# A change to a kernel

A Trainium2 kernel in raw Bass. Each change is traced through the code before it is run; then its result is given, and at the end why.

## The inputs

From the reference program:

~~~python
kernel_name = 'mk_conv_seq_d2_conv_nchw256_12f591'
~~~

The reference program's inputs, by name, type and shape:

~~~text
x: float32 [32, 256, 56, 56]
L0_conv_u: float32 [256, 256]
L0_conv_clampVal: float32 [256]
L1_conv_w_conv1: float32 [256, 256]
L1_conv_g1: float32 [256]
L1_conv_b1: float32 [256]
L1_conv_w_dr: float32 [128, 256]
L1_conv_b_dr: float32 [128]
L1_conv_g_dr: float32 [128]
L1_conv_be_dr: float32 [128]
L1_conv_g_row: float32 [128]
L1_conv_be_row: float32 [128]
L1_conv_w_row: float32 [128, 4, 128]
L1_conv_b_row: float32 [512]
L1_conv_w_fc: float32 [256, 512]
L1_conv_b_fc: float32 [256]
~~~

## The kernel

This version passes the check below. Parts that the changes do not touch are left out, as marked.

~~~python
from contextlib import ExitStack
import concourse.bass as bass
from concourse import mybir
from concourse.alu_op_type import AluOpType as ALU
ACT = mybir.ActivationFunctionType
F32 = mybir.dt.float32
F32R = mybir.dt.float32r
F16 = mybir.dt.float16
U8 = mybir.dt.uint8
AX_X = mybir.AxisListType.X
AX_XY = mybir.AxisListType.XY
P = 128
BANK = 512
BN = 1.0 / (1.0 + 1e-5) ** 0.5
LEVELS = 255.0
HALF = 128.0
TOP = 2.0 ** 15
LIFT = 2.0 ** 14
TINY = 1e-20
def wait_from(eng, semaphore, value):
    if not (isinstance(value, int) and value <= 0):
        eng.wait_ge(semaphore, value)
def layer_kernel(nc, x, u, clamp, w1, g1, b1, wdr, b_dr, g_dr, be_dr, g_row, be_row,
                 w_row, b_row, w_fc, b_fc, out):
    N, C, HH, WW = x.shape
    M = HH * WW
    K = C // P
    J = w_row.shape[1]
    RES = 4
    NL = N - RES
# ... lines 31 to 33 left out
    p0_dram = nc.dram_tensor("p0_scratch", [N, K, P, M], F32, kind="Internal").ap()
    p0_v = p0_dram.rearrange("n k p m -> n p k m")
    with ExitStack() as ctx:
        def sb(name, shape, dt=F32, stack=ctx):
            return stack.enter_context(nc.sbuf_tensor(name, shape, dt))
        def ps(name, shape, stack):
            return stack.enter_context(nc.psum_tensor(name, shape, F32))
        def sem(name):
            return ctx.enter_context(nc.semaphore(name))
        u_sb = sb("u_sb", [P, K, C])
        w1_sb = sb("w1_sb", [P, K, C])
        wdr_sb = sb("wdr_sb", [P, C])
        wrow_sb = sb("wrow_sb", [P, J, P])
        wfc_sb = sb("wfc_sb", [P, K, J * P])
        cv = sb("cv", [P, K])
        ncv = sb("ncv", [P, K])
        g1_sb = sb("g1_sb", [P, K])
        b1_sb = sb("b1_sb", [P, K])
        bfc_sb = sb("bfc_sb", [P, K])
        bdr_sb = sb("bdr_sb", [P, 1])
        gdr_sb = sb("gdr_sb", [P, 1])
        bedr_sb = sb("bedr_sb", [P, 1])
        grow_sb = sb("grow_sb", [P, 1])
        berow_sb = sb("berow_sb", [P, 1])
        brow_sb = sb("brow_sb", [P, J])
        ident = sb("ident", [P, P])
        ones = sb("ones", [P, P])
        mn = sb("mn", [P, K])
        inv = sb("inv", [P, K])
        rconst = sb("rconst", [P, J])
        bd = sb("bd", [P, 1])
        PARTS = 4
        qsum = sb("qsum", [P, K, N + PARTS - 1])
        G = BANK // P
# ... lines 68 to 90 left out
        lo = sb("lo", [P, K])
        qa = sb("qa", [P, K])
# ... lines 93 to 96 left out
        SUBS = 4
        S = M // SUBS
        SC = S // 2
        assert M % (2 * SUBS) == 0 and SC <= BANK
        PER = NL // RES
        assert PER * RES == NL
        p_res = sb("p_res", [P, RES, K, M])
        q_rest = p_res[:, 0].rearrange("p k m -> p (k m)").bitcast(U8).rearrange("p (r k m) -> p r k m", r=4, k=K)
        def q_kept(i):
            if isinstance(i, int) and i == 0:
                return q_first[:]
            return q_rest[:, bass.ds(i, 1)].rearrange("p r k m -> p (r k) m")
        stats = ExitStack()
        xsum = sb("xsum", [P, K, N * SUBS], stack=stats)
        pmax = sb("pmax", [P, K, N * SUBS], stack=stats)
        pmin = sb("pmin", [P, K, N * SUBS], stack=stats)
        TILES = 2 * K
        PAIRS = NL // 2
        EARLY = TILES - 1
        early = sb("early", [P, EARLY, M], stack=stats)
        assert SUBS == TILES and SUBS * S == M
        x_loaded = [sem(f"x_loaded{k}") for k in range(SUBS)]
        p_loaded = [sem(f"p_loaded{t}") for t in range(TILES)]
        p_stored = [sem(f"p_stored{k}") for k in range(SUBS)]
        u_split, relu_done, high_done, split_done = (sem("u_split"), sem("relu_done"), sem("high_done"),
                                                     sem("split_done"))
        mm_done, psum_read, p_ready = sem("mm_done"), sem("psum_read"), sem("p_ready")
        scaled = sem("scaled")
        with ExitStack() as a:
            xs = early[:, 1:3].rearrange("p t m -> p (t m)").rearrange("p (u k s) -> p u k s", u=SUBS, k=K)
            xh = sb("xh", [P, 2, K, S], F32R, stack=a)
            xl = sb("xl", [P, 2, K, S], F32R, stack=a)
            po_low = early[:, 0].rearrange("p (b k s) -> p b k s", b=2, k=K)
            po_late = late[:, 0:2 * K * S].rearrange("p (b k s) -> p b k s", b=2, k=K)
            po = [po_low[:, 0], po_low[:, 1], po_late[:, 0], po_late[:, 1]]
            uh = sb("uh", [P, K, C], F32R, stack=a)
            ul = sb("ul", [P, K, C], F32R, stack=a)
            assert SUBS == len(po)
            pp = ps("pp", [P, 2, K, 2, BANK], a)
            block = a.enter_context(nc.Block())
            def p_psum(k, m):
                return pp[:, k % 2, m, :, 0:SC]
            @block.sync
            def _(sp):
                sp.dma_start(u_sb[:], u.rearrange("(k p) j -> p k j", p=P)).then_inc(u_loaded, 16)
                for k in range(SUBS):
                    sp.dma_start(xs[:, k], x_v[0, :, :, k * S:(k + 1) * S]).then_inc(x_loaded[k], 16)
                for dst, src in [
                    (w1_sb[:], w1.rearrange("(k p) o -> p k o", p=P)), (wdr_sb[:], wdr),
                    (wrow_sb[:], w_row), (wfc_sb[:], w_fc.rearrange("(k p) n -> p k n", p=P)),
                    (brow_sb[:], b_row.rearrange("(p j) -> p j", j=J)),
                ]:
                    sp.dma_start(dst, src).then_inc(params_loaded, 16)
                for dst, src in [(cv, clamp), (g1_sb, g1), (b1_sb, b1), (bfc_sb, b_fc)]:
                    for k in range(K):
                        sp.dma_start(dst[:, k:k + 1], src[k * P:(k + 1) * P].rearrange("(p o) -> p o", o=1)
                                     ).then_inc(params_loaded, 16)
                for dst, src in [(bdr_sb, b_dr), (gdr_sb, g_dr), (bedr_sb, be_dr), (grow_sb, g_row),
                                 (berow_sb, be_row)]:
                    sp.dma_start(dst[:], src.rearrange("(p o) -> p o", o=1)).then_inc(params_loaded, 16)
                def load(n, turn, k):
                    sp.wait_ge(split_done, SUBS * (turn - 1) + k + 1)
                    sp.dma_start(xs[:, k], x_v[n, :, :, k * S:(k + 1) * S]).then_inc(x_loaded[k], 16)
                def store(n, k):
                    sp.wait_ge(p_ready, SUBS * n + k + 1)
                    sp.dma_start(p0_v[n, :, :, k * S:(k + 1) * S], po[k]).then_inc(p_stored[k], 16)
                def load_and_store(n_load, n_store, turn, first=False):
                    for k in range(SUBS):
                        load(n_load, turn, k)
                        if k > 0:
                            store(n_store, k - 1)
                        elif not first:
                            store(n_store - 1, SUBS - 1)
                def group(r, more):
                    load_and_store(PER * r + 1, PER * r, (PER + 1) * r + 1, first=True)
                    with sp.Fori(1, PER - 1) as s:
                        load_and_store(PER * r + s + 1, PER * r + s, (PER + 1) * r + s + 1)
                    load_and_store(NL + r, PER * r + PER - 1, (PER + 1) * r + PER)
                    if more:
                        load(PER * r + PER, (PER + 1) * r + PER + 1, 0)
                    store(PER * r + PER - 1, SUBS - 1)
                    if more:
                        for k in range(1, SUBS):
                            load(PER * r + PER, (PER + 1) * r + PER + 1, k)
                with sp.Fori(0, RES - 1) as r:
                    group(r, True)
                group(RES - 1, False)
                def load_p(t):
                    sp.dma_start(early[:, t], p0_dram[t // K, t % K]).then_inc(p_loaded[t], 16)
                for k in range(SUBS):
                    sp.wait_ge(p_stored[k], 16 * NL + 16)
                load_p(0)
                sp.wait_ge(split_done, SUBS * (N - 1) + 2)
                load_p(1)
                sp.wait_ge(split_done, SUBS * N)
                load_p(2)
            @block.scalar
            def _(act):
                def sample(i):
                    for k in range(SUBS):
                        g = SUBS * i + k
                        act.wait_ge(x_loaded[k], 16 * (i + 1))
                        for m in range(K):
                            last = nc.scalar.activation(xs[:, k, m], xs[:, k, m], ACT.Relu,
                                                        accum_out=xsum[:, m, bass.ds(g, 1)])
                        last.then_inc(relu_done, 1)
                        wait_from(act, mm_done, K * (g - 1))
                        act.wait_ge(relu_done, g + 1)
                        nc.scalar.activation(xh[:, k % 2], xs[:, k], ACT.Copy).then_inc(high_done, 1)
                sample(0)
                with act.Fori(1, N) as i:
                    sample(i)
                for k in range(SUBS):
                    act.wait_ge(p_stored[k], 16 * NL + 16)
                act.wait_ge(params_loaded, 16 * (5 + 4 * K + 5))
                nc.scalar.activation(g1_sb[:], g1_sb[:], ACT.Copy, scale=BN)
                nc.scalar.activation(grow_sb[:], grow_sb[:], ACT.Copy, scale=BN / M)
                nc.scalar.activation(ncv[:], cv[:], ACT.Copy, scale=-1.0)
                for j in range(J):
                    nc.scalar.activation(wfc_t[:, j, 0, :], wrow_sb[:, j, :], ACT.Copy, scale=berow_sb[:, 0:1],
                                         accum_out=rconst[:, j:j + 1])
                nc.scalar.activation(gdr_sb[:], gdr_sb[:], ACT.Copy, scale=BN).then_inc(act_step, 1)
                act.wait_ge(act_step, 1)
                for k in range(K):
                    nc.scalar.activation(w1_sb[:, k], w1_sb[:, k], ACT.Copy, scale=g1_sb[:, k:k + 1])
                for j in range(J):
                    nc.scalar.activation(rconst[:, j:j + 1], rconst[:, j:j + 1], ACT.Identity,
                                         bias=brow_sb[:, j:j + 1])
                nc.scalar.activation(wdr_sb[:], wdr_sb[:], ACT.Copy, scale=gdr_sb[:, 0:1])
                nc.scalar.activation(bd[:], bdr_sb[:], ACT.Identity, scale=gdr_sb[:, 0:1],
                                     bias=bedr_sb[:, 0:1]).then_inc(scaled, 1)
            @block.gpsimd
            def _(pool):
                nc.gpsimd.memset(ones[:], 1.0)
                nc.gpsimd.memset(qsum[:, :, N:], 0.0)
                nc.gpsimd.memset(ident[:], 0.0).then_inc(consts_set, 1)
                pool.wait_ge(consts_set, 1)
                nc.gpsimd.affine_select(out=ident[:], in_=ident[:], compare_op=ALU.not_equal, fill=1.0, base=0,
                                        pattern=[[-1, P]], channel_multiplier=1).then_inc(consts_set, 1)
                def sample(i):
                    for k in range(SUBS):
                        g = SUBS * i + k
                        pool.wait_ge(high_done, g + 1)
                        wait_from(pool, mm_done, K * (g - 1))
                        nc.gpsimd.tensor_tensor(xl[:, k % 2], xs[:, k], xh[:, k % 2].bitcast(F32),
                                                ALU.subtract).then_inc(split_done, 1)
                sample(0)
                with pool.Fori(1, N) as i:
                    sample(i)
            @block.tensor
            def _(pe):
                pe.wait_ge(u_split, 2)
                def sample(i):
                    for k in range(SUBS):
                        g = SUBS * i + k
                        def multiply(m, parts, first, final):
                            for n, (lhs, rhs) in enumerate(parts):
                                for c in range(2):
                                    last = nc.tensor.matmul(
                                        pp[:, k % 2, m, c, 0:SC], lhs, rhs[:, c * SC:(c + 1) * SC],
                                        start=first and n == 0, stop=final and n == len(parts) - 1)
                            return last
                        pe.wait_ge(high_done, g + 1)
                        for m in range(K):
                            wait_from(pe, psum_read, K * (g - 2) + m + 1)
                            multiply(m, [(uw[:, kk, m * P:(m + 1) * P], xh[:, k % 2, kk])
                                         for kk in range(K) for uw in (uh, ul)], True, False)
                        pe.wait_ge(split_done, g + 1)
                        for m in range(K):
                            multiply(m, [(uh[:, kk, m * P:(m + 1) * P], xl[:, k % 2, kk])
                                         for kk in range(K)], False, True).then_inc(mm_done, 1)
                sample(0)
                with pe.Fori(1, N) as i:
                    sample(i)
            @block.vector
            def _(dve):
                dve.wait_ge(u_loaded, 16)
                nc.vector.tensor_copy(uh[:], u_sb[:]).then_inc(u_split, 1)
                dve.wait_ge(u_split, 1)
                nc.vector.tensor_tensor(ul[:], u_sb[:], uh[:].bitcast(F32), ALU.subtract).then_inc(u_split, 1)
                def evacuate(g, k, target, last):
                    for m in range(K):
                        dve.wait_ge(mm_done, K * g + m + 1)
                        copy = nc.vector.tensor_scalar(target(m), p_psum(k, m), 0.0, None, ALU.add, ALU.max,
                                                       accum_out=pmax[:, m, bass.ds(g, 1)])
                        if m == K - 1 and last is not None:
                            copy.then_inc(last, 1)
                        nc.vector.tensor_reduce(pmin[:, m, bass.ds(g, 1)], p_psum(k, m), AX_XY,
                                                ALU.min).then_inc(psum_read, 1)
                def stored_sample(n, turn):
                    for k in range(SUBS):
                        dve.wait_ge(p_stored[k], 16 * n + 16)
                        evacuate(SUBS * turn + k, k,
                                 lambda m: po[k][:, m].rearrange("p (c s) -> p c s", c=2), p_ready)
                def resident_sample(r, turn):
                    for k in range(SUBS):
                        evacuate(SUBS * turn + k, k,
                                 lambda m: p_res[:, bass.ds(r, 1), m, k * S:(k + 1) * S].rearrange(
                                     "p o (c s) -> p (o c) s", c=2), None)
                for k in range(SUBS):
                    dve.sem_inc(p_stored[k], 16)
                with dve.Fori(0, RES) as r:
                    with dve.Fori(0, PER) as s:
                        stored_sample(PER * r + s, (PER + 1) * r + s)
                    resident_sample(r, (PER + 1) * r + PER)
        mean_done, shift_done = sem("mean_done"), sem("shift_done")
        res_quantised, res_summed = sem("res_quantised"), sem("res_summed")
        quantised, summed, parts_summed = sem("quantised"), sem("summed"), sem("parts_summed")
        part_loaded = [sem(f"part_loaded{n}") for n in range(PARTS)]
        def part(n):
            return slice(n * M // PARTS, (n + 1) * M // PARTS)
        turned, turned_read = sem("turned"), sem("turned_read")
        scaled_w, scaled_v, abs_done = sem("scaled_w"), sem("scaled_v"), sem("abs_done")
        sums_done, parts_made, weights_done = sem("sums_done"), sem("parts_made"), sem("weights_done")
        rows_made, rows_spread = sem("rows_made"), sem("rows_spread")
        tiles_in_all = -(-M // P)
        CH = -(-M // BANK)
# ... lines 314 to 316 left out
        MADE = 2
        Y_PLACES = [(i, t) for i in range(6, PAIRS) for t in ((0, 2) if i <= 2 * RES else (0, 1, 2))][1:]
        ORDER = [*range(RES - MADE, RES), *range(RES - MADE)]
        def columns(c):
            return slice(starts[c], starts[c] + widths[c])
        q_halved, y_made, y_kept = sem("q_halved"), sem("y_made"), sem("y_kept")
        with ExitStack() as b:
            q16 = sb("q16", [P, 2, K, BANK], F16, stack=b)
            late_tile = sb("late_tile", [P, M], stack=b)
            pt = [early[:, t] for t in range(EARLY)] + [late_tile[:]]
            qt = sb("qt", [P, TILES, M], U8, stack=b)
            hi = sb("hi", [P, K], stack=b)
            same = sb("same", [P, K], stack=b)
            ud32, w32, v32 = u_t, w1u_t, wdrg_t
            absw, absv = w1_sb, wdr_sb[:].rearrange("p (k o) -> p k o", k=K)
            absu = u_sb
            diags = wfc_sb[:, 0, 0:3 * P].rearrange("p (n c) -> p n c", n=3)
            row_diags = wfc_sb[:, 1].rearrange("p (n c) -> p n c", n=2 * K)
            scaled_u = u_sb
            shift_ps = ps("shift_ps", [P, BANK], b)
            spread_ps = ps("spread_ps", [P, BANK], b)
            shift, sum_w, plain_bh, sum_v, sum_u = (shift_ps[:, n * K:(n + 1) * K] for n in range(5))
            u_ps = ps("u_ps", [P, K, C], b)
            w1_ps = ps("w1_ps", [P, K, C], b)
            w1u_ps = ps("w1u_ps", [P, K, C], b)
            wdr_ps = ps("wdr_ps", [P, BANK], b)
            wfc_ps = ps("wfc_ps", [P, J, K, P], b)
            rows_ps = u_ps
            early_y = wfc_ps.rearrange("p j k o -> p (j k o)").rearrange("p (m w) -> p m w", m=K)
            block = b.enter_context(nc.Block())
            @block.sync
            def _(sp):
                sp.dma_start(pt[EARLY], p0_dram[EARLY // K, EARLY % K]).then_inc(p_loaded[EARLY], 16)
                with sp.Fori(0, NL - 4, 2) as n:
                    for t in range(TILES):
                        sp.wait_ge(quantised, K * n + t + 1)
                        sp.dma_start(pt[t], p0_dram[n + 2 + t // K, t % K]).then_inc(p_loaded[t], 16)
                for t in range(TILES):
                    sp.wait_ge(quantised, K * (NL - 4) + t + 1)
                    if t < TILES - 1:
                        sp.dma_start(pt[t], p0_dram[NL - 2 + t // K, t % K]).then_inc(p_loaded[t], 16)
                for n in range(PARTS):
                    sp.dma_start(pt[TILES - 1][:, part(n)], p0_dram[NL - 1, K - 1, :, part(n)]
                                 ).then_inc(part_loaded[n], 16)
            @block.tensor
            def _(pe):
                pe.wait_ge(scaled, 1)
                for k in range(K):
                    for m in range(K):
                        nc.tensor.transpose(w1_ps[:, m, k * P:(k + 1) * P], w1_sb[:, k, m * P:(m + 1) * P],
                                            ident[:])
                        nc.tensor.transpose(u_ps[:, m, k * P:(k + 1) * P], u_sb[:, k, m * P:(m + 1) * P],
                                            ident[:])
                for m in range(K):
                    last = nc.tensor.transpose(wdr_ps[:, m * P:(m + 1) * P], wdr_sb[:, m * P:(m + 1) * P],
                                               ident[:])
                last.then_inc(turned, 1)
                pe.wait_ge(mean_done, 1)
                for m in range(K):
                    for k in range(K):
                        last = nc.tensor.matmul(shift[:, m:m + 1], u_sb[:, k, m * P:(m + 1) * P],
                                                mn[:, k:k + 1], start=k == 0, stop=k == K - 1)
                last.then_inc(shift_done, 1)
                for j in range(J):
                    for k in range(K):
                        last = nc.tensor.transpose(
                            wfc_ps[:, j, k, :], wfc_sb[:, k].rearrange("o (c j) -> o j c", j=J)[:, j], ident[:])
                last.then_inc(turned, 1)
                pe.wait_ge(turned_read, 1)
                for m in range(K):
                    for k in range(K):
                        last = nc.tensor.matmul(w1u_ps[:, m, :], u_sb[:, k, m * P:(m + 1) * P], w1g_t[:, k],
# ... lines 389 to 423 left out
            def _(act):
                act.wait_ge(turned, 1)
                nc.scalar.activation(w1g_t[:], w1_ps[:], ACT.Copy).then_inc(turned_read, 1)
                nc.scalar.activation(u_t[:], u_ps[:], ACT.Copy)
                nc.scalar.activation(wdrg_t[:], wdr_ps[:, 0:K * P].rearrange("p (k o) -> p k o", k=K), ACT.Copy)
                act.wait_ge(turned, 2)
                nc.scalar.activation(wfc_t[:], wfc_ps[:], ACT.Copy)
                def resident_tile(i, h):
                    act.wait_ge(res_quantised, K * i + h + 1)
                    tile = q_kept(i)[:, h]
                    nc.scalar.activation(tile, tile, ACT.Copy,
                                         accum_out=qsum[:, h, bass.ds(i + NL, 1)]).then_inc(res_summed, 1)
                def two_samples(p):
                    for t in range(TILES):
                        act.wait_ge(quantised, TILES * p + t + 1)
                        nc.scalar.activation(qt[:, t], qt[:, t], ACT.Copy,
                                             accum_out=qsum[:, t % K, bass.ds(2 * p + t // K, 1)]
                                             ).then_inc(summed, 1)
                def last_samples(p):
                    for t in range(TILES - 1):
                        act.wait_ge(quantised, TILES * p + t + 1)
                        nc.scalar.activation(qt[:, t], qt[:, t], ACT.Copy,
                                             accum_out=qsum[:, t % K, 2 * p + t // K:2 * p + t // K + 1]
                                             ).then_inc(summed, 1)
                    for n in range(PARTS - 2):
                        act.wait_ge(quantised, TILES * p + TILES + n)
                        column = NL - 1 if n == 0 else N + n - 1
                        nc.scalar.activation(qt[:, TILES - 1, part(n)], qt[:, TILES - 1, part(n)], ACT.Copy,
                                             accum_out=qsum[:, K - 1, column:column + 1]).then_inc(summed, 1)
                def round_of_pairs(i):
                    for h in range(2):
                        resident_tile(i, h)
                        two_samples(2 * i + h + 1)
                act.wait_ge(turned, 3)
                nc.scalar.activation(w1u_t[:], w1u_ps[:], ACT.Copy).then_inc(turned_read, 1)
                two_samples(0)
                act.wait_ge(scaled_w, 1)
                nc.scalar.activation(absu[:], ud32[:], ACT.Abs)
                nc.scalar.activation(absw[:], w32[:], ACT.Abs).then_inc(abs_done, 1)
                resident_tile(0, 0)
                two_samples(1)
                resident_tile(0, 1)
                two_samples(2)
                act.wait_ge(scaled_v, 1)
                nc.scalar.activation(absv, v32[:], ACT.Abs).then_inc(abs_done, 1)
                for i in range(1, RES):
                    round_of_pairs(i)
                with act.Fori(2 * RES + 1, PAIRS - 1) as p:
                    two_samples(p)
                last_samples(PAIRS - 1)
            @block.vector
            def _(dve):
                steps = [0]
                def settle(ins):
                    steps[0] += 1
                    ins.then_inc(vec_step, 1)
                    dve.wait_ge(vec_step, steps[0])
                dve.wait_ge(relu_done, SUBS * N)
                settle(nc.vector.tensor_reduce(mn[:], xsum[:], AX_X, ALU.add))
                nc.vector.tensor_scalar(mn[:], mn[:], 1.0 / (N * M), None, ALU.mult).then_inc(mean_done, 1)
                nc.vector.tensor_reduce(hi[:], pmax[:], AX_X, ALU.max)
                settle(nc.vector.tensor_reduce(lo[:], pmin[:], AX_X, ALU.min))
                dve.wait_ge(shift_done, 1)
                nc.vector.tensor_tensor(hi[:], hi[:], shift, ALU.subtract)
                settle(nc.vector.tensor_tensor(lo[:], lo[:], shift, ALU.subtract))
                dve.wait_ge(scaled, 1)
                for ext in (hi, lo):
                    settle(nc.vector.tensor_tensor(ext[:], ext[:], ncv[:], ALU.max))
                    settle(nc.vector.tensor_tensor(ext[:], ext[:], cv[:], ALU.min))
                settle(nc.vector.tensor_tensor(hi[:], hi[:], lo[:], ALU.subtract))
                settle(nc.vector.tensor_scalar(same[:], hi[:], 0.0, None, ALU.is_equal))
                nc.vector.tensor_scalar(inv[:], hi[:], 1.0 / LEVELS, None, ALU.mult)
                settle(nc.vector.tensor_tensor(hi[:], hi[:], same[:], ALU.add))
                settle(nc.vector.reciprocal(hi[:], hi[:]))
                nc.vector.tensor_tensor(lo[:], lo[:], shift, ALU.add)
                settle(nc.vector.tensor_scalar(qa[:], hi[:], LEVELS, None, ALU.mult))
                def halve(j):
                    n, c = ORDER[j // CH], j % CH
                    dve.wait_ge(res_summed, K * (n + 1))
                    wait_from(dve, y_made, K * (j - 1))
                    nc.vector.tensor_scalar(q16[:, j % 2, :, 0:widths[c]], q_kept(n)[:, :, columns(c)], HALF, None,
                                            ALU.subtract).then_inc(q_halved, 1)
                def keep_y(j):
                    n, c = ORDER[j // CH], j % CH
                    for m in range(K):
                        dve.wait_ge(y_made, K * j + m + 1)
                        nc.vector.tensor_copy(p_res[:, n, m, columns(c)],
                                              early_y[:, m, 0:widths[c]]).then_inc(y_kept, 1)
                def y_work(i, t):
                    if (i, t) in Y_PLACES:
                        j = Y_PLACES.index((i, t))
                        if 1 <= j <= MADE * CH:
                            keep_y(j - 1)
                        if 0 <= j < MADE * CH:
                            halve(j)
                def two_samples(i, parts=1):
                    for t in range(TILES):
                        if parts > 1 and t == TILES - 1:
# ... lines 522 to 528 left out
                            for n in range(parts - 2, parts):
                                nc.vector.tensor_reduce(qsum[:, K - 1, N + n - 1:N + n], qt[:, t, part(n)], AX_X,
                                                        ALU.add).then_inc(parts_summed, 1)
                            continue
                        dve.wait_ge(p_loaded[t], 16 * (i + 1))
                        wait_from(dve, summed, TILES * (i - 1) + t + 1)
                        nc.vector.tensor_scalar(qt[:, t], pt[t], lo[:, t % K:t % K + 1],
                                                qa[:, t % K:t % K + 1], ALU.subtract, ALU.mult).then_inc(quantised, 1)
                        y_work(i, t)
                def resident_tile(i, h):
                    if i > 0:
                        dve.wait_ge(res_quantised, K)
                    nc.vector.tensor_scalar(q_kept(i)[:, h:h + 1], p_res[:, bass.ds(i, 1), h], lo[:, h:h + 1],
                                            qa[:, h:h + 1], ALU.subtract, ALU.mult).then_inc(res_quantised, 1)
                def round_of_pairs(i):
                    for h in range(2):
                        resident_tile(i, h)
                        two_samples(2 * i + h + 1)
                def scale_by_step():
                    dve.wait_ge(turned_read, 2)
                    for k in range(K):
                        nc.vector.tensor_scalar(ud32[:, k], u_t[:, k], inv[:, k:k + 1], None, ALU.mult)
                        last = nc.vector.tensor_scalar(w32[:, k], w1u_t[:, k], inv[:, k:k + 1], None, ALU.mult)
                    last.then_inc(scaled_w, 1)
# ... lines 553 to 569 left out
                def scale_reducing():
                    for k in range(K):
                        last = nc.vector.tensor_scalar(v32[:, k], wdrg_t[:, k], s_inv[:, k:k + 1], None, ALU.mult)
                    last.then_inc(scaled_v, 1)
                    settle(nc.vector.tensor_scalar(abs_bd[:, 0:1], bd[:], -1.0, None, ALU.mult))
                    settle(nc.vector.tensor_tensor(abs_bd[:, 0:1], abs_bd[:, 0:1], bd[:], ALU.max))
                def split_wide():
                    dve.wait_ge(rows_spread, 1)
                    for k in range(K):
                        nc.vector.tensor_tensor(w32[:, k], w32[:, k], rows_ps[:, 0], ALU.mult)
                        last = nc.vector.tensor_tensor(scaled_u[:, k], ud32[:, k], rows_ps[:, 1], ALU.mult)
                    settle(last)
                    nc.vector.tensor_copy(wh[:], w32[:])
                    settle(nc.vector.tensor_copy(udh[:], scaled_u[:]))
                    nc.vector.tensor_tensor(wl[:], w32[:], wh[:], ALU.subtract)
                    settle(nc.vector.tensor_tensor(udl[:], scaled_u[:], udh[:], ALU.subtract))
                def reducing_scale():
                    dve.wait_ge(sums_done, 2)
                    settle(nc.vector.scalar_tensor_tensor(out=t_inv[:, 0:1], in0=sum_v[:, 0:1], scalar=TOP,
                                                          in1=abs_bd[:, 0:1], op0=ALU.mult, op1=ALU.add))
                    settle(nc.vector.tensor_scalar(t_inv[:, 0:1], t_inv[:, 0:1], TINY, 1.0 / TOP, ALU.max, ALU.mult))
                    settle(nc.vector.reciprocal(t_d[:, 0:1], t_inv[:, 0:1]))
                    settle(nc.vector.tensor_scalar(tb_d[:, 0:1], t_d[:, 0:1], bd[:, 0:1], -1.0, ALU.mult, ALU.mult))
                    for n, v in enumerate((t_d, tb_d, t_inv)):
                        last = nc.vector.tensor_scalar(diags[:, n], ident[:], v[:, 0:1], None, ALU.mult)
                    last.then_inc(parts_made, 1)
                    settle(nc.vector.tensor_tensor(row_scale[:, 0:1], grow_sb[:], t_inv[:, 0:1], ALU.mult))
# ... lines 597 to 637 left out
        LEAD = 2
        HEAD = RES // 2 + 1
        Y_LAG = 4
# ... lines 641 to 655 left out
        with ExitStack() as c_:
            def cb(name, shape, dt=F32):
                return sb(name, shape, dt, stack=c_)
# ... lines 659 to 686 left out
            def phases(eng, phase):
                for r2 in range(HEAD):
                    phase(r2, 0)
                    phase(r2, 1)
                with eng.Fori(HEAD, N // 2 - 1) as i:
                    phase(i, 0)
                    phase(i, 1)
                phase(N // 2 - 1, 0)
                phase(N // 2 - 1, 1)
                phase(N // 2, 0)
                phase(N // 2, 1)
            def exists(r2, a, back=0, ahead=0):
                first, final = (r2, r2) if isinstance(r2, int) else (HEAD, N // 2 - 2)
                n = 2 * first + a - back + ahead
                n_last = 2 * final + a - back + ahead
                assert (n >= 0) == (n_last >= 0) and (n < N) == (n_last < N)
                return 0 <= n < N
            def first_chunk(r2, a):
                return 2 * CH * r2 + CH * a
            def has(r2, a, s, lag):
                return exists(r2, a, back=-((s - lag) // CH))
            def output_chunk(r2, a, s):
                return first_chunk(r2, a) - CH + s - Y_LAG, 1 - a if s >= Y_LAG else a, (s - Y_LAG) % CH
            def made(o):
                return isinstance(o, int) and o < MADE * CH
            def has_no_y(r2, a, s):
                return not has(r2, a, s, CH + Y_LAG) or made(output_chunk(r2, a, s)[0])
            def converted_chunk(r2, a, s):
                return 2 * r2 + a + (s + LEAD) // CH, (s + LEAD) % CH
            def from_dram(r2, a, s):
                first = r2 if isinstance(r2, int) else HEAD
                return 2 * first + a + (s + LEAD) // CH >= RES
            FINAL = CH * (N - 1)
            def final(o):
                return isinstance(o, int) and o >= FINAL
            final_ps = [y_ps, z_ps, d_ps.rearrange("p m g c -> p m (g c)")]
            @block.sync
            def _(sp):
                def load(i, c):
                    sp.dma_start(pc[:, :, columns(c)], p0_v[i, :, :, columns(c)]).then_inc(chunk_loaded[c], 16)
                for c in range(CH):
                    load(0, c)
                def store(n, a, first, end):
                    part = slice(starts[first], starts[end - 1] + widths[end - 1])
                    which = NL + ORDER[n] if isinstance(n, int) and n < RES else n - RES
                    if final(CH * n if isinstance(n, int) else None):
                        for m in range(K):
                            sp.wait_ge(half_free[m], end)
                    else:
                        sp.wait_ge(y_free, K + K * (CH * n + end))
                    sp.dma_start(out_v[which, :, :, part], yo[:, a, :, part]).then_inc(out_stored[a], 16)
                def phase(r2, a):
                    for s in range(CH):
                        if from_dram(r2, a, s) and has(r2, a, s, -LEAD - CH):
                            n, c = converted_chunk(r2, a, s)
                            sp.wait_ge(chunk_quantised, CH * (n - RES) + c + 1)
                            load(n - RES + 1, c)
                        if s == Y_LAG and exists(r2, a, back=2) and exists(r2, a):
                            store(2 * r2 + a - 2, a, 0, CH)
                phases(sp, phase)
                parts_before = [(0, 3), (3, 5), (5, CH)]
                for first, end in parts_before:
                    store(N - 2, 0, first, end)
                last_parts = [(c, c + 1) for c in range(CH)]
                for first, end in last_parts:
                    store(N - 1, 1, first, end)
                sp.wait_ge(out_stored[0], 16 * (N // 2 - 1 + len(parts_before)) + 16)
                sp.wait_ge(out_stored[1], 16 * (N // 2 - 1 + len(last_parts)) + 16)
# ... lines 755 to 763 left out
                def constant_of_y():
                    for m in range(K):
                        for k in range(K):
                            last = nc.tensor.matmul(ch_ps[:, m:m + 1], ud32[:, k, m * P:(m + 1) * P], mq[:, k:k + 1],
                                                    start=k == 0, stop=k == K - 1)
                    last.then_inc(constant_done, 1)
# ... lines 770 to 800 left out
                def spread(r2, a, s):
                    n = 2 * r2 + a
                    if s == 2 and exists(r2, a, back=1):
                        pe.wait_ge(diag_done, n)
                        pe.wait_ge(hl_copied, n)
                        wait_from(pe, att_done, n - 1)
                        nc.tensor.matmul(ch_ps[:, 0:P], hl_sb[:], ident[:], start=True, stop=True)
                        nc.tensor.matmul(ch_ps[:, P:2 * P], ones[:], dg[:], start=True,
                                         stop=True).then_inc(spread_done, 1)
# ... lines 810 to 845 left out
                def logits(r2, a, s):
                    n = 2 * r2 + a
                    if s == Y_LAG and exists(r2, a, back=1):
                        pe.wait_ge(weighted_done, J * n)
                        for m in range(K):
                            last = nc.tensor.matmul(ch_ps[:, 2 * P + m:2 * P + m + 1], weighted[:, m],
                                                    ones[:, 0:1], start=True, stop=True)
                        last.then_inc(logits_done, 1)
# ... lines 854 to 887 left out
            def _(act):
# ... lines 889 to 892 left out
                def phase(r2, a):
                    for s in range(CH):
                        g = first_chunk(r2, a) + s
                        if has(r2, a, s, 2):
# ... lines 897 to 902 left out
                            nc.scalar.activation(gg[0:dq, (CH * a + s) % 2, 0:dt, 0:P], g32[0:dq, 0:dt],
                                                 ACT.Copy).then_inc(gh_done, 1)
                        if exists(r2, a):
                            par, w = (CH * a + s) % 2, widths[s]
# ... lines 907 to 913 left out
                            nc.scalar.activation(hh[:, par, :, 0:w], h32[:, par, :, 0:w],
                                                 ACT.Copy).then_inc(hh_done, 1)
                        n = 2 * r2 + a
                        if s == Y_LAG and exists(r2, a, back=1):
# ... lines 918 to 949 left out
            def _(dve):
                steps = [0]
                def settle(ins):
                    steps[0] += 1
                    ins.then_inc(prepare_step, 1)
                    dve.wait_ge(prepare_step, steps[0])
                def convert(a, c, quantised_bytes):
                    nc.vector.tensor_scalar(qr[:, a, :, columns(c)], quantised_bytes, HALF, None,
                                            ALU.subtract).then_inc(q_converted, 1)
                def quantise(n, c):
                    i, par, w = n - RES, c % 2, widths[c]
                    dve.wait_ge(chunk_loaded[c], 16 * i + 16)
                    for k in range(K):
                        last = nc.vector.tensor_scalar(q8[:, par, k, 0:w], pc[:, k, columns(c)], lo[:, k:k + 1],
                                                       qa[:, k:k + 1], ALU.subtract, ALU.mult)
                    last.then_inc(chunk_quantised, 1)
                    dve.wait_ge(chunk_quantised, CH * i + c + 1)
                    return q8[:, par, :, 0:w]
                dve.wait_ge(summed, TILES * PAIRS + PARTS - 3)
                dve.wait_ge(parts_summed, 2)
                dve.wait_ge(res_summed, K * RES)
                settle(nc.vector.tensor_reduce(mq, qsum[:], AX_X, ALU.add))
                nc.vector.tensor_scalar(mq, mq, 1.0 / (N * M), HALF, ALU.mult, ALU.subtract).then_inc(mean_q, 1)
                for c in range(LEAD):
                    convert(0, c, q_kept(ORDER[0])[:, :, columns(c)])
                dve.wait_ge(constant_done, 1)
                nc.vector.tensor_tensor(sb_h[:], bh, cov_ps[:, 0:K], ALU.subtract).then_inc(bias_done, 1)
                nc.vector.memset(gg[:], 1.0).then_inc(gg_set, 1)
                dve.wait_ge(constant_done, 2)
                nc.vector.tensor_tensor(cy, mn[:], ch_ps[:, 0:K], ALU.subtract).then_inc(constant_read, 1)
                def low_half_of_h(r2, a, s):
                    g, par = first_chunk(r2, a) + s, (CH * a + s) % 2
                    if exists(r2, a):
                        w = widths[s]
                        dve.wait_ge(hh_done, g + 1)
                        nc.vector.tensor_tensor(hl[:, par, :, 0:w], h32[:, par, :, 0:w], hh[:, par, :, 0:w],
                                                ALU.subtract).then_inc(h_split, 1)
                def rectified_g(r2, a, s):
                    g, par = first_chunk(r2, a) + s, (CH * a + s) % 2
                    if has(r2, a, s, 1):
                        dw = widths[(s - 1) % CH]
                        dt, dq = -(-dw // P), min(P, dw)
                        dve.wait_ge(d_done, g)
                        wait_from(dve, g_split, g - 1)
                        nc.vector.scalar_tensor_tensor(out=g32[0:dq, 0:dt], in0=d_ps[0:dq, 1 - par, 0:dt],
                                                       scalar=1.0 / LIFT, in1=nb[0:dq, 0:dt], op0=ALU.mult,
                                                       op1=ALU.max).then_inc(d_read, 1)
                def low_half_of_g(r2, a, s):
                    if has(r2, a, s, 2):
                        g, par = first_chunk(r2, a) + s, (CH * a + s) % 2
                        dw = widths[(s - 2) % CH]
                        dt, dq = -(-dw // P), min(P, dw)
                        dve.wait_ge(gh_done, g - 1)
                        nc.vector.tensor_tensor(gg[0:dq, par, 0:dt, P:2 * P], g32[0:dq, 0:dt],
                                                gg[0:dq, par, 0:dt, 0:P], ALU.subtract).then_inc(g_split, 1)
                def phase(r2, a):
                    n = 2 * r2 + a
                    for s in range(CH):
# ... lines 1008 to 1025 left out
                        if s == 1 and exists(r2, a, back=1):
# ... lines 1027 to 1031 left out
                            dve.wait_ge(hl_copied, n)
                            nc.vector.tensor_tensor(a_sb[:], cov_ps[:, 0:P], hl_sb[:], ALU.add).then_inc(cov_read, 1)
                        if s == 2 and exists(r2, a, back=1):
                            dve.wait_ge(spread_done, n)
                            dve.wait_ge(cov_read, n)
                            nc.vector.scalar_tensor_tensor(out=a_sb[:], in0=ch_ps[:, P:2 * P], scalar=s_sb[:, 0:1],
                                                           in1=a_sb[:], op0=ALU.mult,
                                                           op1=ALU.add).then_inc(cov_centred, 1)
                            dve.wait_ge(cov_centred, 2 * n - 1)
                            nc.vector.tensor_tensor(cov_sb[:], ch_ps[:, 0:P], a_sb[:],
# ... lines 1042 to 1076 left out
_INS = ["x", "L0_conv_u", "L0_conv_clampVal", "L1_conv_w_conv1", "L1_conv_g1", "L1_conv_b1", "L1_conv_w_dr",
        "L1_conv_b_dr", "L1_conv_g_dr", "L1_conv_be_dr", "L1_conv_g_row", "L1_conv_be_row", "L1_conv_w_row",
        "L1_conv_b_row", "L1_conv_w_fc", "L1_conv_b_fc"]
def kernel(**inputs):
# ... lines 1081 to 1086 left out
    for name in _INS:
        a = _np.ascontiguousarray(inputs[name])
        arrays[f"in_{name}_dram"] = a
        args.append(nc.dram_tensor(f"in_{name}_dram", a.shape, _mybir.dt.from_np(a.dtype), kind="ExternalInput").ap())
    shape = inputs["x"].shape
    args.append(nc.dram_tensor("out_0_dram", shape, _mybir.dt.float32, kind="ExternalOutput").ap())
# ... lines 1093 to 1096 left out
~~~

## The check

Each version is built for the chip and then run in the instruction-level simulator with its race detector on. The run must end, and the outputs must be finite and agree with the reference within bounds. A version can fail by a data race, a semaphore race, a deadlock, NaN or inf, wrong values, a read of memory that it has not written, or a refusal by the build. The simulator fills memory that was never written with NaN and refuses most reads of bytes that still belong to an earlier tile.

## Change 1, to the kernel above

~~~diff
--- before.py
+++ after.py
@@ -46,7 +46,9 @@
         wrow_sb = sb("wrow_sb", [P, J, P])
         wfc_sb = sb("wfc_sb", [P, K, J * P])
         cv = sb("cv", [P, K])
-        ncv = sb("ncv", [P, K])
+        cv2 = sb("cv2", [P, 2, K])
+        ncv2 = sb("ncv2", [P, 2, K])
+        shift2 = sb("shift2", [P, 2, K])
         g1_sb = sb("g1_sb", [P, K])
         b1_sb = sb("b1_sb", [P, K])
         bfc_sb = sb("bfc_sb", [P, K])
@@ -108,8 +110,9 @@
             return q_rest[:, bass.ds(i, 1)].rearrange("p r k m -> p (r k) m")
         stats = ExitStack()
         xsum = sb("xsum", [P, K, N * SUBS], stack=stats)
-        pmax = sb("pmax", [P, K, N * SUBS], stack=stats)
-        pmin = sb("pmin", [P, K, N * SUBS], stack=stats)
+        pmax = sb("pmax", [P, K, N * SUBS + 1], stack=stats)
+        pmin = sb("pmin", [P, K, N * SUBS + 1], stack=stats)
+        LATEST = (N - 1) * SUBS
         TILES = 2 * K
         PAIRS = NL // 2
         EARLY = TILES - 1
@@ -122,6 +125,7 @@
                                                      sem("split_done"))
         mm_done, psum_read, p_ready = sem("mm_done"), sem("psum_read"), sem("p_ready")
         scaled = sem("scaled")
+        x_summed, mean_done, shift_done = sem("x_summed"), sem("mean_done"), sem("shift_done")
         with ExitStack() as a:
             xs = early[:, 1:3].rearrange("p t m -> p (t m)").rearrange("p (u k s) -> p u k s", u=SUBS, k=K)
             xh = sb("xh", [P, 2, K, S], F32R, stack=a)
@@ -133,6 +137,8 @@
             ul = sb("ul", [P, K, C], F32R, stack=a)
             assert SUBS == len(po)
             pp = ps("pp", [P, 2, K, 2, BANK], a)
+            shift = pp[:, 0, 0, 0, BANK - K:BANK]
+            assert SC <= BANK - K
             block = a.enter_context(nc.Block())
             def p_psum(k, m):
                 return pp[:, k % 2, m, :, 0:SC]
@@ -211,7 +217,9 @@
                 act.wait_ge(params_loaded, 16 * (5 + 4 * K + 5))
                 nc.scalar.activation(g1_sb[:], g1_sb[:], ACT.Copy, scale=BN)
                 nc.scalar.activation(grow_sb[:], grow_sb[:], ACT.Copy, scale=BN / M)
-                nc.scalar.activation(ncv[:], cv[:], ACT.Copy, scale=-1.0)
+                for n in range(2):
+                    nc.scalar.activation(cv2[:, n], cv[:], ACT.Copy)
+                    nc.scalar.activation(ncv2[:, n], cv[:], ACT.Copy, scale=-1.0)
                 for j in range(J):
                     nc.scalar.activation(wfc_t[:, j, 0, :], wrow_sb[:, j, :], ACT.Copy, scale=berow_sb[:, 0:1],
                                          accum_out=rconst[:, j:j + 1])
@@ -268,6 +276,12 @@
                 sample(0)
                 with pe.Fori(1, N) as i:
                     sample(i)
+                pe.wait_ge(mean_done, 1)
+                for m in range(K):
+                    for k in range(K):
+                        last = nc.tensor.matmul(shift[:, m:m + 1], u_sb[:, k, m * P:(m + 1) * P],
+                                                mn[:, k:k + 1], start=k == 0, stop=k == K - 1)
+                last.then_inc(shift_done, 1)
             @block.vector
             def _(dve):
                 dve.wait_ge(u_loaded, 16)
@@ -288,18 +302,34 @@
                         dve.wait_ge(p_stored[k], 16 * n + 16)
                         evacuate(SUBS * turn + k, k,
                                  lambda m: po[k][:, m].rearrange("p (c s) -> p c s", c=2), p_ready)
-                def resident_sample(r, turn):
-                    for k in range(SUBS):
-                        evacuate(SUBS * turn + k, k,
-                                 lambda m: p_res[:, bass.ds(r, 1), m, k * S:(k + 1) * S].rearrange(
-                                     "p o (c s) -> p (o c) s", c=2), None)
+                def resident_sub(r, turn, k):
+                    evacuate(SUBS * turn + k, k,
+                             lambda m: p_res[:, bass.ds(r, 1), m, k * S:(k + 1) * S].rearrange(
+                                 "p o (c s) -> p (o c) s", c=2), None)
+                def stored_samples(r):
+                    with dve.Fori(0, PER) as s:
+                        stored_sample(PER * r + s, (PER + 1) * r + s)
                 for k in range(SUBS):
                     dve.sem_inc(p_stored[k], 16)
-                with dve.Fori(0, RES) as r:
-                    with dve.Fori(0, PER) as s:
-                        stored_sample(PER * r + s, (PER + 1) * r + s)
-                    resident_sample(r, (PER + 1) * r + PER)
-        mean_done, shift_done = sem("mean_done"), sem("shift_done")
+                with dve.Fori(0, RES - 1) as r:
+                    stored_samples(r)
+                    for k in range(SUBS):
+                        resident_sub(r, (PER + 1) * r + PER, k)
+                stored_samples(RES - 1)
+                resident_sub(RES - 1, N - 1, 0)
+                dve.wait_ge(psum_read, K * LATEST)
+                nc.vector.tensor_reduce(pmax[:, :, N * SUBS:], pmax[:, :, 0:LATEST], AX_X, ALU.max)
+                nc.vector.tensor_reduce(pmin[:, :, N * SUBS:], pmin[:, :, 0:LATEST], AX_X, ALU.min)
+                resident_sub(RES - 1, N - 1, 1)
+                dve.wait_ge(relu_done, SUBS * N)
+                nc.vector.tensor_reduce(mn[:], xsum[:], AX_X, ALU.add).then_inc(x_summed, 1)
+                dve.wait_ge(x_summed, 1)
+                nc.vector.tensor_scalar(mn[:], mn[:], 1.0 / (N * M), None, ALU.mult).then_inc(mean_done, 1)
+                for k in range(2, SUBS):
+                    resident_sub(RES - 1, N - 1, k)
+                dve.wait_ge(shift_done, 1)
+                for n in range(2):
+                    nc.vector.tensor_copy(shift2[:, n], shift)
         res_quantised, res_summed = sem("res_quantised"), sem("res_summed")
         quantised, summed, parts_summed = sem("quantised"), sem("summed"), sem("parts_summed")
         part_loaded = [sem(f"part_loaded{n}") for n in range(PARTS)]
@@ -325,8 +355,9 @@
             late_tile = sb("late_tile", [P, M], stack=b)
             pt = [early[:, t] for t in range(EARLY)] + [late_tile[:]]
             qt = sb("qt", [P, TILES, M], U8, stack=b)
-            hi = sb("hi", [P, K], stack=b)
-            same = sb("same", [P, K], stack=b)
+            ext = sb("ext", [P, 2, K], stack=b)
+            spread_of_p = sb("spread_of_p", [P, K], stack=b)
+            nonzero = sb("nonzero", [P, K], stack=b)
             ud32, w32, v32 = u_t, w1u_t, wdrg_t
             absw, absv = w1_sb, wdr_sb[:].rearrange("p (k o) -> p k o", k=K)
             absu = u_sb
@@ -335,7 +366,7 @@
             scaled_u = u_sb
             shift_ps = ps("shift_ps", [P, BANK], b)
             spread_ps = ps("spread_ps", [P, BANK], b)
-            shift, sum_w, plain_bh, sum_v, sum_u = (shift_ps[:, n * K:(n + 1) * K] for n in range(5))
+            sum_w, plain_bh, sum_v, sum_u = (shift_ps[:, n * K:(n + 1) * K] for n in range(4))
             u_ps = ps("u_ps", [P, K, C], b)
             w1_ps = ps("w1_ps", [P, K, C], b)
             w1u_ps = ps("w1u_ps", [P, K, C], b)
@@ -371,12 +402,6 @@
                     last = nc.tensor.transpose(wdr_ps[:, m * P:(m + 1) * P], wdr_sb[:, m * P:(m + 1) * P],
                                                ident[:])
                 last.then_inc(turned, 1)
-                pe.wait_ge(mean_done, 1)
-                for m in range(K):
-                    for k in range(K):
-                        last = nc.tensor.matmul(shift[:, m:m + 1], u_sb[:, k, m * P:(m + 1) * P],
-                                                mn[:, k:k + 1], start=k == 0, stop=k == K - 1)
-                last.then_inc(shift_done, 1)
                 for j in range(J):
                     for k in range(K):
                         last = nc.tensor.transpose(
@@ -478,25 +503,19 @@
                     steps[0] += 1
                     ins.then_inc(vec_step, 1)
                     dve.wait_ge(vec_step, steps[0])
-                dve.wait_ge(relu_done, SUBS * N)
-                settle(nc.vector.tensor_reduce(mn[:], xsum[:], AX_X, ALU.add))
-                nc.vector.tensor_scalar(mn[:], mn[:], 1.0 / (N * M), None, ALU.mult).then_inc(mean_done, 1)
-                nc.vector.tensor_reduce(hi[:], pmax[:], AX_X, ALU.max)
-                settle(nc.vector.tensor_reduce(lo[:], pmin[:], AX_X, ALU.min))
-                dve.wait_ge(shift_done, 1)
-                nc.vector.tensor_tensor(hi[:], hi[:], shift, ALU.subtract)
-                settle(nc.vector.tensor_tensor(lo[:], lo[:], shift, ALU.subtract))
+                nc.vector.tensor_reduce(ext[:, 0], pmax[:, :, LATEST:], AX_X, ALU.max)
+                settle(nc.vector.tensor_reduce(ext[:, 1], pmin[:, :, LATEST:], AX_X, ALU.min))
+                settle(nc.vector.tensor_tensor(ext[:], ext[:], shift2[:], ALU.subtract))
                 dve.wait_ge(scaled, 1)
-                for ext in (hi, lo):
-                    settle(nc.vector.tensor_tensor(ext[:], ext[:], ncv[:], ALU.max))
-                    settle(nc.vector.tensor_tensor(ext[:], ext[:], cv[:], ALU.min))
-                settle(nc.vector.tensor_tensor(hi[:], hi[:], lo[:], ALU.subtract))
-                settle(nc.vector.tensor_scalar(same[:], hi[:], 0.0, None, ALU.is_equal))
-                nc.vector.tensor_scalar(inv[:], hi[:], 1.0 / LEVELS, None, ALU.mult)
-                settle(nc.vector.tensor_tensor(hi[:], hi[:], same[:], ALU.add))
-                settle(nc.vector.reciprocal(hi[:], hi[:]))
-                nc.vector.tensor_tensor(lo[:], lo[:], shift, ALU.add)
-                settle(nc.vector.tensor_scalar(qa[:], hi[:], LEVELS, None, ALU.mult))
+                settle(nc.vector.tensor_tensor(ext[:], ext[:], ncv2[:], ALU.max))
+                settle(nc.vector.tensor_tensor(ext[:], ext[:], cv2[:], ALU.min))
+                settle(nc.vector.tensor_tensor(spread_of_p[:], ext[:, 0], ext[:, 1], ALU.subtract))
+                settle(nc.vector.scalar_tensor_tensor(out=nonzero[:], in0=spread_of_p[:], scalar=0.0,
+                                                      in1=spread_of_p[:], op0=ALU.is_equal, op1=ALU.add))
+                settle(nc.vector.reciprocal(nonzero[:], nonzero[:]))
+                nc.vector.tensor_tensor(lo[:], ext[:, 1], shift2[:, 0], ALU.add)
+                nc.vector.tensor_scalar(inv[:], spread_of_p[:], 1.0 / LEVELS, None, ALU.mult)
+                settle(nc.vector.tensor_scalar(qa[:], nonzero[:], LEVELS, None, ALU.mult))
                 def halve(j):
                     n, c = ORDER[j // CH], j % CH
                     dve.wait_ge(res_summed, K * (n + 1))
~~~

### Trace

1. The hunks, in order.
   - `ncv` is replaced by `cv2`, `ncv2` and `shift2`, each [P,2,K].
   - `pmax` and `pmin` gain one column (index N*SUBS), and `LATEST = (N-1)*SUBS` is added.
   - Semaphore `x_summed` is new. `mean_done` and `shift_done` are created earlier.
   - In block a, `shift = pp[:, 0, 0, 0, BANK - K:BANK]`, with `assert SC <= BANK - K`.
   - ACT fills `cv2` and `ncv2`.
   - PE computes the shift matmuls at the end of block a.
   - DVE's last resident sample is unrolled. Early reductions, the mean and a copy of `shift` to `shift2` are placed in or after it.
   - In block b, `hi` and `same` give way to `ext`, `spread_of_p` and `nonzero`. `shift` leaves `shift_ps`, and the PE shift matmuls and the DVE mean code go.
   - The DVE prologue is rewritten on pairs.

2. Space. The three new tiles hold 2K floats per partition each, and the two statistics tiles grow by K floats each. The total cannot be formed because allocations are left out, and the growth is well under 200 bytes. `pp` is unchanged: 2·K·2 banks of 512 floats, which at K=2 is all 8 banks. The new `shift` therefore lies inside an existing bank, namely the bank of `pp[:, 0, 0, 0]`.

3. Do the early reductions read complete columns? Group g writes `pmax[:, m, g]` and then `pmin[:, m, g]`, and the latter increments `psum_read`. Groups 0 to LATEST-1 give K·LATEST increments. `dve.wait_ge(psum_read, K * LATEST)` asks for exactly these before reading columns 0:LATEST. `resident_sub(RES - 1, N - 1, 0)` writes column LATEST, outside the range, and its own increments come from DVE after the counted ones, so they do no harm. DVE is strict FIFO, so the pmax write, issued before the counted pmin reduce, is covered too. In block b, `pmax[:, :, LATEST:]` spans LATEST to LATEST+4: four subs plus the partial result at N*SUBS. All five are written, so this closes.

4. Can the new wait on `relu_done` in the middle of the last sample deadlock? DVE has evacuated subs 0 and 1 of sample N-1 and waits for SUBS·N. ACT's last relu, g=4N-1, comes after its high copy for g=4N-2, which waits `mm_done >= K*(4N-3)`. That means all matmuls through g=4N-4, sub 0. PE's group 4N-4 waits `psum_read` only up to K·(4N-6)+K, which is group 4N-6, long evacuated. The relu for sub 3 increments before its own `mm_done` wait. `x_loaded[3]` depends on the previous sample's split, which needs no DVE work from subs 2 and 3. The wait is met; there is no cycle.

5. The mean. `tensor_reduce(mn, xsum)` increments `x_summed`, DVE waits for 1, then scales and increments `mean_done`. Every xsum column is covered by `relu_done = SUBS*N`, since ACT is FIFO and each group's last relu increments. PE waits `mean_done >= 1` before reading `mn`. `u_sb` was loaded under `u_loaded`, which DVE waited on before the two `u_split` increments that PE waits on. Operands are written and ordered, both fp32 in SBUF.

6. The loops. `dve.Fori(0, RES - 1)` with stored samples and four resident subs, then `stored_samples(RES - 1)` with an integer r, then four subs at turn N-1. Since (PER+1)·RES = NL+RES = N, turn (PER+1)(RES-1)+PER is N-1. Group numbers continue without a gap.

7. Who may be using the bank of `shift` when PE writes it? On PE the order is all samples' matmuls, then `pe.wait_ge(mean_done, 1)`, then the shift matmuls into `pp[:, 0, 0, 0, BANK-K:BANK]`. On DVE the order is subs 0 and 1, `mean_done` incremented, then `for k in range(2, SUBS): resident_sub(...)`. Sub 2 has k % 2 = 0, so `p_psum(2, 0)` is `pp[:, 0, 0, :, 0:SC]`, whose first half is that same bank. Both `tensor_scalar` and `tensor_reduce` read it, after `mean_done` has been issued.

8. Does a semaphore order the shift matmuls after those reads? PE's last `psum_read` wait is in group 4N-1: K·(4N-3)+m+1, which at m=K-1 is K·(4N-2). That counts groups through 4N-3, sub 1. Sub 2 is group 4N-2, and its `psum_read` increments are never waited on by PE. The only added wait is `mean_done`, met before sub 2's evacuation begins.

9. Does an order the other way exist? DVE's wait before sub 2 is `mm_done >= K*(4N-2)+m+1`, which concerns sub 2's own matmuls. `shift_done` is waited on only after sub 3. So neither "shift before reads" nor "reads before shift" holds. With `mean_done` at 1 and PE through with sub 3, the shift matmuls can run while DVE reads sub 2, m=0. Sub 3 writes only `pp[:, 1]`, and its matmuls need nothing from sub 2's evacuation.

10. Are disjoint columns enough? `assert SC <= BANK - K` keeps the bytes apart, so the values of sub 2 are not overwritten. A `start=True` clears only written-bits of the bank, and sub 2's accumulation is finished by then in PE order. But the output covers all 128 partitions, the same as the DVE read. The Trainium skill's PSUM page states that a TensorE write and a VectorE read of one bank and quadrant together raise a collision even at disjoint columns, and that guarding must go by bank. The old code had `shift` in its own `shift_ps` in block b, where no evacuation ran. This is an unordered same-bank pair.

11. Remaining places. `tensor_copy(shift2[:, n], shift)` waits `shift_done`, a legal PSUM read into SBUF. `ext[:, 0]` and `ext[:, 1]` are settled before the paired subtract. `cv2` and `ncv2` are written by ACT before the instruction that increments `scaled`, which DVE waits on. `reciprocal(nonzero)` follows the sum with `is_equal`, so it is never of zero when the spread is nonnegative. `lo`, `inv` and `qa` end in one settle on a FIFO queue. `sum_w` and the others shift down K columns in `shift_ps`, and five became four. Whether left-out lines still name `hi`, `same` or `ncv` cannot be seen.

12. Weighing. Arithmetic, column counts and waits against deadlock hold. The one fault is PE's shift write against DVE's sub-2 reads in the first bank of `pp`, with no semaphore path either way. Whether they overlap in time depends on how quickly PE finishes sub 3 against DVE's evacuation of sub 2, but the missing order is present on every schedule. The forecast is a race report for a PSUM bank conflict. The remaining chance of passing lies in the disjoint bytes and a timing in which the two do not meet.

Verdict before the run: it fails with a data race (chance of passing: 24 in 100).

### Result

The version failed with a data race.

~~~text
PsumBankConflict: PSUM bank conflict (core 0): PE WRITE(pp) and the earlier DVE READ(pp) both use PSUM bank 0, partitions 0-31, and nothing orders them: the earlier instruction is DVE instruction #512 and engine PE is only synchronized with DVE instructions through #510.
Prior Instruction I-1432 : DVE TensorReduce out=[dt.float32@pmin_set+126:[[258, 128], [1, 1]]] in=[dt.float32@pp_set:[[4096, 128], [512, 2], [1, 392]]] op=AluOpType.min axis=AxisListType.XY  update:S[psum_read]++1
Current Instruction I-960 :  PE Matmult wait:S[mean_done]>=1 out=[dt.float32@pp_set+510:[[4096, 128], [1, 1]]] in=[dt.float32@mn_set:[[2, 128], [1, 1]], dt.float32@u_sb_set:[[512, 128], [1, 128]]] start_tensor_calc=True stop_tensor_calc=False tile_size=(128, 128) tile_position=(0, 0) 
~~~

## Trying a fix

Steps 7 to 9 found it: I-960 is the first shift matmul, at `pp` column 510. I-1432 is the `pmin` reduce of column 126 = 4N-2 (N=32), m=0. PE needs that group's `psum_read` count, K*(4N-2)+1; no later group reads bank 0.

~~~diff
--- before.py
+++ after.py
@@ -278,4 +278,5 @@
                     sample(i)
                 pe.wait_ge(mean_done, 1)
+                pe.wait_ge(psum_read, K * (SUBS * N - 2) + 1)
                 for m in range(K):
                     for k in range(K):
~~~

The wait orders every shift matmul after sub 2's m=0 reduce, and DVE order puts the `tensor_scalar` before it. Later increments come from DVE after the counted ones, so they do not race. Sub 2's evacuation needs only matmuls that PE issued earlier, so no cycle arises. Sub 3 reads `pp[:, 1]`, outside bank 0. What remains is a hidden second fault, such as a left-out line that still names a removed tile. Chance of passing: 88 in 100.

The patched version passed the check.

The run confirms that this one wait orders the pair the message named, and that no second fault showed; the patched version was not run on a chip. The patch cures the fault with the exact count, leaves m=1 of sub 2 and all of sub 3 free to overlap, and gives up only a start of the shift matmuls before sub 2's m=0 reduce. The mean code could instead have been moved after sub 2; that was not run.

## Why change 1 failed

The deciding rule is on the Trainium skill's PSUM page: order between engines is owed per bank and quadrant, so disjoint columns do not help.

By that page an overlap on a chip raises `PSUM_COLLISION` and gives the reader mostly wrong data; whether the two overlap in time was not run.

In the passing kernel `shift` lay in `shift_ps` in the later block, where no evacuation of `pp` ran, and DVE waited for `shift_done` before reading it.

The trace in hindsight. Steps 7 to 10 decided it, and they hold but for one phrase. Step 10 says the old code had `shift` "in its own `shift_ps`"; five names, `shift, sum_w, plain_bh, sum_v, sum_u`, were sliced from that tile. The finding does not rest on it.

The result settles step 12's doubt over "disjoint bytes" and timing: the checker objects to the shared bank and to the absence of an order. Step 11 left open, rightly, whether unseen lines still name `hi`, `same` or `ncv`; the patched version passed without touching them.

To carry over. When a matmul is moved to reuse spare columns of a PSUM bank that VectorE still evacuates, check that a semaphore wait orders the matmul against every VectorE access to the bank and quadrants that it writes, either before or after it. A wait that counts the last such access covers the earlier ones in VectorE's order. Disjoint columns or ready operands are not enough.
